# A change to a kernel

A Trainium2 kernel in raw Bass. Each change is traced through the code before it is run; then its result is given, and at the end why.

## The inputs

The reference program's inputs, by name, type and shape:

~~~text
L0_attn_x: float32 [4, 2048, 512]
L0_attn_w_in: float32 [512, 1024]
L0_attn_b_in: float32 [1024]
L0_attn_w_gx: float32 [8, 128, 64]
L0_attn_b_gx: float32 [512]
L0_attn_w_ga: float32 [8, 128, 64]
L0_attn_b_ga: float32 [512]
L0_attn_a_real_param: float32 [512]
L0_attn_a_imag_param: float32 [512]
L0_attn_w_out: float32 [1024, 512]
L0_attn_b_out: float32 [512]
L0_ffn_t_emb: float32 [4, 512]
L0_ffn_sw1: float32 [512, 1024]
L0_ffn_sb1: float32 [1024]
L0_ffn_sw3: float32 [512, 1024]
L0_ffn_sb3: float32 [1024]
L0_ffn_sw2: float32 [1024, 512]
L0_ffn_sb2: float32 [512]
L0_ffn_w1: float32 [8, 512, 512]
L0_ffn_b1: float32 [8, 512]
L0_ffn_w2: float32 [8, 512, 512]
L0_ffn_b2: float32 [8, 512]
~~~

## The kernel

This version passes the check below. Parts that the changes do not touch are left out, as marked.

~~~python
from contextlib import ExitStack
import math
import concourse.bass as bass
from concourse import mybir
F32 = mybir.dt.float32
F32R = mybir.dt.float32r
ALU = mybir.AluOpType
ACT = mybir.ActivationFunctionType
P = 128
B, S, D = 4, 2048, 512
N = B * S
DH = 1024
KC = D // P
HC = DH // P
T = 512
G = T // P
NT = N // T
# ... lines 18 to 23 left out
TWO_PI_SAFE = 6.283185
# ... lines 25 to 27 left out
def wait(eng, sem, n):
    if isinstance(n, int) and n <= 0:
        return
    eng.wait_ge(sem, n)
def after_wait(eng):
    eng.nop(nofuse=True)
def phase_a(nc, d, NT=NT):
    with ExitStack() as ctx:
        def sb(name, shape, dt=F32):
            return ctx.enter_context(nc.sbuf_tensor(name, shape, dt))
        def sem(name):
            return ctx.enter_context(nc.semaphore(name))
# ... lines 40 to 48 left out
        xh = sb("xh", [P, 2, KC, T])
# ... lines 50 to 52 left out
        gain = sb("gain", [P, KC, T])
        turns = sb("turns", [P, KC, T])
        frac = sb("frac", [P, KC, T])
        sin = sb("sin", [P, KC, T])
        cos = sb("cos", [P, KC, T])
        h = sb("h", [P, 2, KC, T])
# ... lines 59 to 68 stand in the diff
        a_imag = sb("a_imag", [P, KC])
        half_turn = sb("half_turn", [P, KC])
        sp = sb("sp", [P, 6, KC])
# ... lines 72 to 78 stand in the diff
        x_bn = sb("x_bn", [P, G, 6])
        x_mv = sb("x_mv", [P, G, 2])
# ... lines 81 to 84 left out
        psum = ctx.enter_context(nc.psum_tensor("psum_a", [P, 8, 512], F32))
        OUT0 = 4
        consts_loaded = sem("consts_loaded")
# ... lines 88 to 92 left out
        dve_consts = sem("dve_consts")
        dve_small = sem("dve_small")
        act_small = sem("act_small")
# ... lines 96 to 112 left out
        round_done = sem("round_done")
        frac_done = sem("frac_done")
# ... lines 115 to 128 stand in the diff
        h_done = sem("h_done")
        carry_done = sem("carry_done")
# ... lines 131 to 134 left out
        y_normed = sem("y_normed")
        x1_ready = sem("x1_ready")
# ... lines 137 to 142 stand in the diff
            return rows[bass.ds(t, 1)].rearrange("o p g d -> p (o g) d")
        def steps(eng, step):
            step(0)
            with eng.Fori(0, (NT - 2) // 2) as i:
# ... lines 147 to 149 left out
        def first(t):
            return isinstance(t, int) and t == 0
        def last(t):
            return isinstance(t, int) and t == LAST
        block = ctx.enter_context(nc.Block())
        @block.sync
        def _(sp_):
            sp_.dma_start(x_in[:], tile_of(x_rows, 0)).then_inc(xin_loaded, 16)
# ... lines 158 to 164 stand in the diff
            sp_.dma_start(x_res[:], tile_of(x_rows, 0)).then_inc(xres_loaded, 16)
            sp_.wait_ge(xn_done, G)
            sp_.dma_start(x_in[:], tile_of(x_rows, 1)).then_inc(xin_loaded, 16)
            def step(t):
                if not first(t):
# ... lines 170 to 175 left out
            def step_in(t):
                sp_.wait_ge(xn_done, G * (t + 2))
                after_wait(sp_)
                sp_.dma_start(x_in[:], tile_of(x_rows, t + 2)).then_inc(xin_loaded, 16)
# ... lines 180 to 189 stand in the diff
            sp_.dma_start(tile_of(x1_rows, LAST), x_res[:]).then_inc(x1_stored, 16)
            sp_.wait_ge(x1_stored, 16 * NT)
        @block.gpsimd
        def _(pool):
            pool.memset(neg_half[:], -0.5).then_inc(pool_consts, 1)
            pool.wait_ge(pool_consts, 1)
            def scales(mv, sc, small, n, done):
                after_wait(pool)
                pool.tensor_scalar(sc[:, 0], mv[:, :, 1], EPS, 1.0, ALU.add, ALU.mult).then_inc(small, 1)
                pool.tensor_scalar(sc[:, 1], mv[:, :, 0], -1.0, 0.0, ALU.mult, ALU.add).then_inc(small, 1)
# ... lines 200 to 203 left out
                pool.tensor_tensor(sc[:, 1], sc[:, 1], sc[:, 0], ALU.mult).then_inc(done, 1)
            def norm_x(t):
                pool.wait_ge(x_stats, G * (t + 1))
                wait(pool, xn_done, G * t)
                scales(x_mv[:], x_sc[:], x_small, 4 * t, x_small)
                pool.wait_ge(x_small, 4 * t + 4)
                wait(pool, transposed, G * t)
                after_wait(pool)
                for j in range(G):
                    pool.tensor_scalar(xn[:, j], x_in[:, j], x_sc[:, 0, j:j + 1], x_sc[:, 1, j:j + 1],
                                       ALU.mult, ALU.add).then_inc(xn_done, 1)
            def norm_y(t):
# ... lines 216 to 226 stand in the diff
            with pool.Fori(0, (NT - 2) // 2 - 1) as i:
                for u in range(2):
                    step(2 * i + (1 + u))
            step(NT - 3)
            step(NT - 2)
# ... lines 232 to 234 left out
        def _(pe):
            def transposes(t):
                for j in range(G):
                    pe.wait_ge(xn_done, G * t + j + 1)
                    if j < 2:
                        wait(pe, tanh_done, 2 * HC * t - 4 + 2 * j if not first(t) else 0)
                    else:
                        pe.wait_ge(xt_lo_done, G * t + j - 1)
                    for c in range(KC):
                        mm = pe.transpose(psum[:, j % 2, c * P:(c + 1) * P], xn[:, j, c * P:(c + 1) * P], ident[:])
                    mm.then_inc(transposed, 1)
            def project(t):
                for k, n in enumerate((0, 4, 1, 5, 2, 6, 3, 7)):
# ... lines 248 to 252 left out
                    for kc in range(KC):
                        w_hi = win_hi[:, kc, n * P:(n + 1) * P]
# ... lines 255 to 259 left out
            def gates(t):
                for n in range(HC):
# ... lines 262 to 265 left out
                    pe.matmul(psum[:, n % 4, :], wgate[:, n], xh[:, n // KC, n % KC],
                              start=True, stop=True).then_inc(gate_mm_done, 1)
            def out_project(t):
                for j in range(G):
# ... lines 270 to 282 stand in the diff
            project(0)
            gates(0)
            def step(t):
                if not last(t):
                    transposes(t + 1)
                if not first(t):
                    out_project(t - 1)
                if not last(t):
                    project(t + 1)
# ... lines 292 to 298 stand in the diff
        def _(act):
            act.wait_ge(win_loaded, 16)
# ... lines 301 to 309 stand in the diff
                for j in range(G):
                    act.wait_ge(transposed, G * t + j + 1)
                    if j == 0:
                        wait(act, win_done, HC * t)
                    act.activation(xt_hi[:, :, j * P:(j + 1) * P],
                                   psum[:, j % 2, :].rearrange("p (c q) -> p c q", c=KC),
                                   ACT.Copy).then_inc(xt_hi_done, 1)
            def xh_evacuate(t):
                for k, n in enumerate((0, 4, 1, 5, 2, 6, 3, 7)):
                    act.wait_ge(win_done, HC * t + k + 1)
                    wait(act, fwd_done, 2 * (KC * (t - 1) + k // 2 + 1))
                    act.activation(xh[:, n // KC, n % KC], psum[:, k % 4, :], ACT.Identity,
                                   bias=b_in[:, n:n + 1]).then_inc(xh_done, 1)
            def tanhs(t):
                for n in range(HC):
                    act.wait_ge(gate_mm_done, HC * t + n + 1)
                    wait(act, gain_done, KC * (t - 1) + n // 2 + 1)
                    wait(act, mag2_done, KC * t)
                    to = slice(64 * (n % 2), 64 * (n % 2) + 64)
                    act.activation(tanh_x[to, n // 2], psum[0:64, n % 4, :], ACT.Tanh,
                                   bias=b_gate[0:64, n:n + 1], scale=0.5).then_inc(tanh_done, 1)
                    act.activation(tanh_a[to, n // 2], psum[64:128, n % 4, :], ACT.Tanh,
                                   bias=b_gate[64:128, n:n + 1], scale=0.5).then_inc(tanh_done, 1)
# ... lines 333 to 339 stand in the diff
                    wait(act, scan_done, 2 * (KC * (t - 1) + c + 1))
                    act.activation(mag[:, c], tanh_a[:, c], ACT.Exp, bias=mag_k[:, c:c + 1],
# ... lines 342 to 356 stand in the diff
                    act.wait_ge(abs_done, KC * t + c + 1)
                    act.activation(cos[:, c], cos[:, c], ACT.Sin, bias=halfpi[:, 0:1],
                                   scale=-TWO_PI_SAFE).then_inc(cos_done, 1)
            def y_normalise(t):
                for j in range(G):
                    act.wait_ge(y_scaled, G * t + j + 1)
# ... lines 363 to 369 stand in the diff
                if not last(t):
                    xt_high(t + 1)
# ... lines 372 to 381 left out
        def _(dve):
            def x_statistics(t):
                dve.wait_ge(xin_loaded, 16 * (t + 1))
                wait(dve, x_stats, G * t)
                wait(dve, xn_done, G * t)
# ... lines 387 to 392 left out
            def xt_low(t):
                for j in range(G):
                    dve.wait_ge(xt_hi_done, G * t + j + 1)
                    at = slice(j * P, (j + 1) * P)
                    dve.tensor_tensor(xt_lo[:, :, at], psum[:, j % 2, :].rearrange("p (c q) -> p c q", c=KC),
# ... lines 398 to 411 stand in the diff
                dve.tensor_tensor(win_lo[:, kc], hw[:, kc], win_hi[:, kc].bitcast(F32),
                                  ALU.subtract).then_inc(win_lo_done, 1)
            small = [2]
            def link(ins):
                small[0] += 1
# ... lines 417 to 423 stand in the diff
            link(dve.reciprocal(sp[:, 3], sp[:, 2]))
            link(dve.tensor_tensor(sp[:, 3], sp[:, 3], sp[:, 1], ALU.mult))
            link(dve.tensor_tensor(sp[:, 4], sp[:, 3], sp[:, 3], ALU.mult))
            link(dve.tensor_scalar(sp[:, 5], sp[:, 4], 1 / 17, 1 / 15, ALU.mult, ALU.add))
# ... lines 428 to 430 left out
            link(dve.tensor_tensor(sp[:, 5], sp[:, 5], sp[:, 3], ALU.mult))
            link(dve.tensor_scalar(sp[:, 2], a_real[:], 0.0, 0.5, ALU.max, ALU.mult))
            link(dve.tensor_tensor(sp[:, 5], sp[:, 5], sp[:, 2], ALU.add))
            link(dve.tensor_scalar(mag_k[:], sp[:, 5], LOG_A_SCALE, None, ALU.mult))
# ... lines 435 to 450 stand in the diff
                for c in range(KC):
                    dve.wait_ge(round_done, KC * t + c + 1)
                    dve.scalar_tensor_tensor(frac[:, c], frac[:, c], MAGIC, turns[:, c],
                                             ALU.subtract, ALU.subtract).then_inc(frac_done, 1)
# ... lines 455 to 459 left out
            def gains(t):
                for c in range(KC):
                    dve.wait_ge(norm_done, KC * t + c + 1)
                    dve.scalar_tensor_tensor(gain[:, c], tanh_x[:, c], 1.0, gain[:, c],
                                             ALU.add, ALU.mult).then_inc(gain_done, 1)
                for c in range(KC):
# ... lines 466 to 488 stand in the diff
                dve.wait_ge(mag_done, KC * (t + 1))
                for c in range(KC):
                    for ri in range(2):
# ... lines 492 to 504 stand in the diff
                at = slice(t + 1, t + 2) if isinstance(t, int) else bass.ds(t + 1, 1)
                dve.tensor_scalar(carry[:], h[:, :, :, T - 1], keep[:, at], None, ALU.mult).then_inc(carry_done, 1)
            def y_stat(t, j):
                dve.wait_ge(out_done, G * t + j + 1)
                dve.bn_stats(y_bn[:, j], psum[:, OUT0 + j, :]).then_inc(y_bn_done, 1)
                dve.wait_ge(y_bn_done, G * t + j + 1)
                after_wait(dve)
                dve.bn_aggr(y_mv[:, j], y_bn[:, j]).then_inc(y_stats, 1)
            def y_add(t, j):
                dve.wait_ge(y_normed, G * t + j + 1)
                dve.wait_ge(xres_loaded, 16 * (t + 1))
                dve.tensor_tensor(x_res[:, j], psum[:, OUT0 + j, :], x_res[:, j], ALU.add).then_inc(x1_ready, 1)
            def finish(t):
                for j in range(G):
                    y_stat(t, j)
                    if j > 0:
                        y_add(t, j - 1)
                y_add(t, G - 1)
# ... lines 523 to 530 stand in the diff
                    finish(t - 1)
                if not (isinstance(t, int) and t >= NT - 2):
# ... lines 533 to 542 left out
def phase_b(nc, d, NQ=NE):
    with ExitStack() as ctx:
        def sb(name, shape, dt=F32):
            return ctx.enter_context(nc.sbuf_tensor(name, shape, dt))
        def sem(name):
            return ctx.enter_context(nc.semaphore(name))
# ... lines 549 to 552 left out
        w2_hi, w2_lo = sb("w2_hi", [P, 2, KC, D], F32R), sb("w2_lo", [P, 2, KC, D], F32R)
        stage = sb("stage", [P, RING, D])
        xt_hi, xt_lo = sb("fx_hi", [P, KC, T], F32R), sb("fx_lo", [P, KC, T], F32R)
        x1 = sb("x1_tile", [P, 2, G, D])
# ... lines 557 to 565 stand in the diff
        neg_half = sb("f_neg_half", [P, G])
        x_bn, x_mv, x_sc = sb("fx_bn", [P, G, 6]), sb("fx_mv", [P, G, 2]), sb("fx_sc", [P, 2, G])
        y_bn, y_mv, y_sc = sb("fy_bn", [P, G, 6]), sb("fy_mv", [P, G, 2]), sb("fy_sc", [P, 2, G])
        psum = ctx.enter_context(nc.psum_tensor("psum_b", [P, 8, 512], F32))
        HID0, OUT0 = 2, 4
        consts_loaded = sem("f_consts_loaded")
        pool_consts = sem("f_pool_consts")
        x1_loaded = [sem(f"f_x1_loaded{k}") for k in range(2)]
# ... lines 574 to 581 stand in the diff
        x_stats = sem("f_x_stats")
# ... lines 583 to 587 left out
        hid_mm_done = sem("f_hid_mm_done")
        act_done = sem("f_act_done")
        prod_done = sem("f_prod_done")
        hid_hi_done = sem("f_hid_hi_done")
# ... lines 592 to 598 stand in the diff
        y_scaled = sem("f_y_scaled")
        y_normed = sem("f_y_normed")
        x2_ready = sem("f_x2_ready")
        OLD, SHARED, NEW = range(3)
        kinds = [OLD] * KC + [SHARED] * (HS // P) + [NEW] * KC
        UN = len(kinds)
        starts = [sum(2 if x == SHARED else 1 for x in kinds[:k]) for k in range(UN + 1)]
        HM = starts[UN]
# ... lines 607 to 609 left out
        def rows_of(rows, q, hf):
            at = slice(hf * G, (hf + 1) * G)
# ... lines 612 to 625 left out
        def is_last(m):
            return isinstance(m, int) and m == 2 * NQ - 1
        def first(m):
            return isinstance(m, int) and m == 0
# ... lines 630 to 649 left out
        def _(sp):
# ... lines 651 to 654 left out
            def of_expert(j, k):
                src, kk = (w1d, k) if k < KC else (w2d, k - KC)
# ... lines 657 to 663 left out
                return d["sw2"].rearrange("(k p) n -> k p n", p=P)[half * KC + k - 2 * KC]
# ... lines 665 to 674 stand in the diff
                if n == 7:
                    sp.dma_start(x1[:, 1], rows_of(x1_rows, 0, 1)).then_inc(x1_loaded[1], 16)
            def step(m, q, hf, par):
                if not first(m):
                    sp.wait_ge(x2_ready, G * m)
                    after_wait(sp)
                    prev_q, prev_hf = (q, 0) if hf == 1 else (q - 1, 1)
                    sp.dma_start(rows_of(out_rows, prev_q, prev_hf), x1[:, 1 - hf]).then_inc(x2_stored[1 - hf], 16)
                    if not is_last(m):
                        n_stored = q + 1 if hf == 1 else q
                        sp.wait_ge(x2_stored[1 - hf], 16 * n_stored)
                        after_wait(sp)
# ... lines 687 to 697 stand in the diff
                        after_wait(sp)
                        load_piece(None, k % RING, of_expert(q + 2, k))
            steps(sp, step)
            sp.wait_ge(x2_ready, G * 2 * NQ)
            sp.dma_start(rows_of(out_rows, NQ - 1, 1), x1[:, 1]).then_inc(x2_stored[1], 16)
            for k in range(2):
                sp.wait_ge(x2_stored[k], 16 * NQ)
# ... lines 705 to 740 left out
        def _(pe):
            def transposes(m, js):
                for j in js:
                    pe.wait_ge(xn_done, G * m + j + 1)
                    wait(pe, xt_lo_done, G * m + j - 1)
                    for c in range(KC):
                        mm = pe.transpose(psum[:, j % 2, c * P:(c + 1) * P], xn[:, j % 2, c * P:(c + 1) * P],
                                          ident[:])
                    mm.then_inc(transposed, 1)
# ... lines 750 to 755 left out
            def hidden(m, par, k):
                kind = kinds[k]
                if kind == SHARED:
                    at = slice((k - KC) * P, (k - KC + 1) * P)
# ... lines 760 to 764 left out
                    pe.wait_ge(hid_lo_done, UN * m + k)
# ... lines 766 to 769 left out
                if kind == NEW and c == 0:
                    pe.wait_ge(act_done, UN * m + k)
                elif kind == NEW and c == 1:
                    pe.wait_ge(hid_lo_done, UN * m + k - 1)
                else:
# ... lines 775 to 781 stand in the diff
                else:
                    c = k if kind == OLD else k - (UN - KC)
# ... lines 784 to 805 stand in the diff
                for k in range(UN):
                    if first(m) and k in (0, 4, 8, 12):
                        pe.wait_ge(piece_lo_done, {0: 8, 4: 20, 8: 32, 12: 40}[k])
# ... lines 809 to 825 stand in the diff
            def xt_high(m, js):
                for j in js:
                    act.wait_ge(transposed, G * m + j + 1)
                    if j == 0:
                        wait(act, hid_mm_done, HM * m)
                    act.activation(xt_hi[:, :, j * P:(j + 1) * P],
                                   psum[:, j % 2, :].rearrange("p (c q) -> p c q", c=KC),
                                   ACT.Copy).then_inc(xt_hi_done, 1)
# ... lines 834 to 841 left out
            def activate(m, q, k):
                kind = kinds[k]
                act.wait_ge(hid_mm_done, HM * m + starts[k] + 1)
                if kind == SHARED:
                    wait(act, prod_done, (HS // P) * m + k - KC)
                    act.activation(gate[:], psum[:, HID0, :], ACT.Silu,
                                   bias=b_s1[:, k - KC:k - KC + 1]).then_inc(act_done, 1)
                else:
# ... lines 850 to 852 left out
                    at = slice(col, col + 1) if isinstance(col, int) else bass.ds(col, 1)
                    bank = psum[:, HID0 + c % 2, :]
                    after_wait(act)
                    act.activation(bank, bank, ACT.Gelu, bias=b_r1[:, at]).then_inc(act_done, 1)
            def hidden_high(m, k):
                kind = kinds[k]
                if kind == SHARED:
                    act.wait_ge(prod_done, (HS // P) * m + k - KC + 1)
                    bank = psum[:, HID0 + 1, :]
                else:
                    act.wait_ge(act_done, UN * m + k + 1)
                    bank = psum[:, HID0 + (k if kind == OLD else k - (UN - KC)) % 2, :]
                if k >= 2:
                    act.wait_ge(out_unit_done, (UN - 1) * m + k - 1)
                elif k == 1:
                    wait(act, out_done, G * m)
# ... lines 869 to 897 stand in the diff
        def _(dve):
            def x_statistics(m, q, hf):
                dve.wait_ge(x1_loaded[hf], 16 * (q + 1))
                wait(dve, x_stats, G * m)
                wait(dve, xn_done, G * m)
# ... lines 903 to 908 left out
            def xt_low(m, js):
                for j in js:
                    dve.wait_ge(xt_hi_done, G * m + j + 1)
                    at = slice(j * P, (j + 1) * P)
                    dve.tensor_tensor(xt_lo[:, :, at], psum[:, j % 2, :].rearrange("p (c q) -> p c q", c=KC),
                                      xt_hi[:, :, at].bitcast(F32), ALU.subtract).then_inc(xt_lo_done, 1)
# ... lines 915 to 920 left out
            def product(m, k):
                if kinds[k] != SHARED:
                    return
                bank = psum[:, HID0 + 1, :]
                dve.wait_ge(hid_mm_done, HM * m + starts[k] + 2)
                dve.wait_ge(act_done, UN * m + k + 1)
                dve.scalar_tensor_tensor(bank, bank, b_s3[:, k - KC:k - KC + 1], gate[:], ALU.add,
                                         ALU.mult).then_inc(prod_done, 1)
            def hidden_low(m, k):
                kind = kinds[k]
                bank = psum[:, HID0 + (1 if kind == SHARED else (k if kind == OLD else k - (UN - KC)) % 2), :]
# ... lines 932 to 942 stand in the diff
                dve.bn_aggr(y_mv[:, j], y_bn[:, j]).then_inc(y_stats, 1)
# ... lines 944 to 984 stand in the diff
def lay_out(inputs):
    import numpy as np
    def rows(w):
        return np.ascontiguousarray(w.reshape(-1, P, w.shape[-1]).transpose(1, 0, 2))
# ... lines 989 to 992 left out
    return {
        "x": np.ascontiguousarray(a["attn_x"].reshape(N, D)),
        "w_in": rows(a["attn_w_in"]),
        "b_in": cols(a["attn_b_in"]),
        "w_gate": np.ascontiguousarray(np.concatenate([a["attn_w_gx"], a["attn_w_ga"]], axis=2).transpose(1, 0, 2)),
        "b_gate": np.ascontiguousarray(gate_b),
# ... lines 999 to 1005 stand in the diff
        "b_s3": cols(a["ffn_sb3"]),
# ... lines 1007 to 1013 stand in the diff
    phase_a(nc, d)
# ... lines 1015 to 1025 left out
~~~

## The check

Each version is built for the chip and then run in the instruction-level simulator with its race detector on. The run must end, and the outputs must be finite and agree with the reference within bounds. A version can fail by a data race, a semaphore race, a deadlock, NaN or inf, wrong values, a read of memory that it has not written, or a refusal by the build. The simulator fills memory that was never written with NaN and refuses most reads of bytes that still belong to an earlier tile.

## Change 1, to the kernel above

~~~diff
--- before.py
+++ after.py
@@ -59,10 +59,11 @@
         cross = sb("cross", [P, 2, KC, T])
         ones = sb("ones", [P, T])
         ident = sb("ident", [P, P])
-        bout_row = sb("bout_row", [1, D])
-        bout_hi = sb("bout_hi", [1, D], F32R)
-        bout_lo = sb("bout_lo", [1, D], F32R)
-        ones_row = sb("ones_row", [1, P], F32R)
+        bout_raw = sb("bout_raw", [2, D])
+        bout_hi = sb("bout_hi", [2, D], F32R)
+        bout = sb("bout", [2, D], F32R)
+        low_row = sb("low_row", [2, 1])
+        ones_row = sb("ones_row", [2, P], F32R)
         b_in = sb("b_in", [P, HC])
         b_gate = sb("b_gate", [P, HC])
         a_real = sb("a_real", [P, KC])
@@ -72,7 +73,6 @@
         mag_k = sb("mag_k", [P, KC])
         mag2_k = sb("mag2_k", [P, KC])
         halfpi = sb("halfpi", [P, 1])
-        ln_half = sb("ln_half", [P, 1])
         keep = sb("keep", [P, NT + 1])
         carry = sb("carry", [P, 2, KC])
         neg_half = sb("neg_half", [P, G])
@@ -115,14 +115,18 @@
         mag_done = sem("mag_done")
         mag2_done = sem("mag2_done")
         z_done = sem("z_done")
-        log_done = sem("log_done")
         norm_done = sem("norm_done")
         gain_done = sem("gain_done")
         sin_done = sem("sin_done")
         abs_done = sem("abs_done")
         cos_done = sem("cos_done")
         gsin_done = sem("gsin_done")
+        gcos_done = sem("gcos_done")
+        cross_done = sem("cross_done")
+        cross_pool_done = sem("cross_pool_done")
         fwd_mul_done = sem("fwd_mul_done")
+        back_cross_done = sem("back_cross_done")
+        back_pool_done = sem("back_pool_done")
         fwd_done = sem("fwd_done")
         scan_done = sem("scan_done")
         back_mul_done = sem("back_mul_done")
@@ -137,6 +141,7 @@
         x_rows = d["x"].rearrange("(t g p) d -> t p g d", g=G, p=P)
         x1_rows = d["x1"].rearrange("(t g p) d -> t p g d", g=G, p=P)
         LAST = NT - 1
+        POOL_CHUNKS, DVE_CHUNKS = (0, 1), (2, 3)
         def tile_of(rows, t):
             if isinstance(t, int):
                 return rows[t]
@@ -158,7 +163,7 @@
             sp_.dma_start(h[:].rearrange("p a c t -> p (a c t)"),
                           d["w_in"].rearrange("p k n -> p (k n)")).then_inc(win_loaded, 16)
             for dst, src in ((b_in, "b_in"), (b_gate, "b_gate"), (a_real, "a_real"), (a_imag, "a_imag"),
-                             (ident, "ident"), (bout_row, "b_out")):
+                             (ident, "ident"), (bout_raw, "b_out"), (low_row, "low_row")):
                 sp_.dma_start(dst[:], d[src]).then_inc(consts_loaded, 16)
             sp_.dma_start(wgate[:], d["w_gate"]).then_inc(consts_loaded, 16)
             sp_.dma_start(wout[:], d["w_out"]).then_inc(wout_loaded, 16)
@@ -180,10 +185,10 @@
             step_in(0)
             with sp_.Fori(0, (NT - 2) // 2 - 1) as i:
                 for u in range(2):
+                    step_in(2 * i + (1 + u))
                     step(2 * i + (1 + u))
-                    step_in(2 * i + (1 + u))
+            step_in(NT - 3)
             step(NT - 3)
-            step_in(NT - 3)
             step(NT - 2)
             step(LAST)
             sp_.wait_ge(x1_ready, G * NT)
@@ -216,11 +221,26 @@
                 for j in range(G):
                     pool.wait_ge(y_stats, G * t + j + 1)
                     scales(y_mv[:, j:j + 1], y_sc[:, :, j:j + 1], y_small, 3 * (G * t + j), y_scaled)
+            def both(plane, c):
+                return plane[:, c:c + 1, :].to_broadcast([P, 2, T])
+            def cross_products(t):
+                for c in POOL_CHUNKS:
+                    pool.wait_ge(gsin_done, KC * t + c + 1)
+                    wait(pool, h_done, 2 * KC * t)
+                    pool.tensor_tensor(cross[:, :, c], xh[:, :, c], both(turns, c), ALU.mult).then_inc(
+                        cross_pool_done, 1)
+            def back_cross_products(t):
+                for c in POOL_CHUNKS:
+                    pool.wait_ge(scan_done, 2 * (KC * t + c + 1))
+                    pool.tensor_tensor(cross[:, :, c], h[:, :, c], both(sin, c), ALU.mult).then_inc(
+                        back_pool_done, 1)
             norm_x(0)
             norm_x(1)
             def step(t):
+                cross_products(t)
                 if not first(t):
                     norm_y(t - 1)
+                back_cross_products(t)
                 if not (isinstance(t, int) and t >= NT - 2):
                     norm_x(t + 2)
             step(0)
@@ -270,13 +290,12 @@
                     if j == 0:
                         pe.wait_ge(h_done, 2 * KC * (t + 1))
                     bank = psum[:, OUT0 + j, :]
-                    pe.matmul(bank, ones_row[:], bout_hi[:], start=True, stop=False)
-                    pe.matmul(bank, ones_row[:], bout_lo[:], start=False, stop=False)
+                    pe.matmul(bank, ones_row[:], bout[:], start=True, stop=False)
                     for k in range(HC):
                         mm = pe.matmul(bank, h[:, k // KC, k % KC, j * P:(j + 1) * P], wout[:, k],
                                        start=False, stop=(k == HC - 1))
                     mm.then_inc(out_done, 1)
-            pe.wait_ge(consts_loaded, 16 * 7)
+            pe.wait_ge(consts_loaded, 16 * 8)
             transposes(0)
             pe.wait_ge(win_hi_done, KC)
             pe.wait_ge(win_lo_done, KC)
@@ -292,7 +311,7 @@
                     gates(t + 1)
                 if first(t):
                     pe.wait_ge(wout_loaded, 16)
-                    pe.wait_ge(dve_consts, 5)
+                    pe.wait_ge(dve_consts, 4)
             steps(pe, step)
             out_project(LAST)
         @block.scalar
@@ -301,9 +320,9 @@
             hw = h[:].rearrange("p a c t -> p (a c t)").rearrange("p (k n) -> p k n", k=KC)
             for kc in range(KC):
                 act.activation(win_hi[:, kc], hw[:, kc], ACT.Copy).then_inc(win_hi_done, 1)
-            act.wait_ge(consts_loaded, 16 * 7)
+            act.wait_ge(consts_loaded, 16 * 8)
             act.activation(sp[:, 0], a_real[:], ACT.Abs).then_inc(act_small, 1)
-            act.activation(bout_hi[:], bout_row[:], ACT.Copy).then_inc(act_small, 1)
+            act.activation(bout_hi[:], bout_raw[:], ACT.Copy).then_inc(act_small, 1)
             act.wait_ge(act_small, 2)
             act.activation(sp[:, 1], sp[:, 0], ACT.Exp, scale=-1.0).then_inc(act_small, 1)
             def xt_high(t):
@@ -333,7 +352,7 @@
             def exps(t):
                 for c in range(KC):
                     act.wait_ge(tanh_done, 2 * HC * t + 4 * (c + 1))
-                    wait(act, gsin_done, 2 * KC * t)
+                    wait(act, gcos_done, KC * t)
                     act.activation(gain[:, c], tanh_a[:, c], ACT.Exp, bias=mag2_k[:, c:c + 1],
                                    scale=mag2_k[:, c:c + 1]).then_inc(mag2_done, 1)
                 for c in range(KC):
@@ -342,15 +361,11 @@
                                    scale=mag_k[:, c:c + 1]).then_inc(mag_done, 1)
                 for c in range(KC):
                     act.wait_ge(z_done, KC * t + c + 1)
-                    act.activation(gain[:, c], gain[:, c], ACT.Ln, scale=-1.0).then_inc(log_done, 1)
-                for c in range(KC):
-                    act.wait_ge(log_done, KC * t + c + 1)
-                    act.activation(gain[:, c], gain[:, c], ACT.Exp, bias=ln_half[:, 0:1],
-                                   scale=0.5).then_inc(norm_done, 1)
+                    act.activation(gain[:, c], gain[:, c], ACT.Sqrt, scale=-0.25).then_inc(norm_done, 1)
             def sines(t):
                 for c in range(KC):
                     act.wait_ge(frac_done, KC * t + c + 1)
-                    wait(act, back_mul_done, 2 * (KC * (t - 1) + c + 1))
+                    wait(act, back_mul_done, KC * t)
                     act.activation(sin[:, c], frac[:, c], ACT.Sin, scale=-TWO_PI_SAFE).then_inc(sin_done, 1)
                     act.activation(cos[:, c], frac[:, c], ACT.Abs).then_inc(abs_done, 1)
                 for c in range(KC):
@@ -363,7 +378,7 @@
                     act.activation(psum[:, OUT0 + j, :], psum[:, OUT0 + j, :], ACT.Identity,
                                    bias=y_sc[:, 1, j:j + 1], scale=y_sc[:, 0, j:j + 1]).then_inc(y_normed, 1)
             xt_high(0)
-            act.wait_ge(dve_consts, 5)
+            act.wait_ge(dve_consts, 4)
             xh_evacuate(0)
             tanhs(0)
             def step(t):
@@ -398,14 +413,13 @@
                                       xt_hi[:, :, at].bitcast(F32), ALU.subtract).then_inc(xt_lo_done, 1)
             dve.memset(ones[:], 1.0).then_inc(dve_consts, 1)
             dve.memset(halfpi[:], math.pi / 2).then_inc(dve_consts, 1)
-            dve.memset(ln_half[:], math.log(0.5)).then_inc(dve_consts, 1)
             dve.memset(carry[:], 0.0).then_inc(carry_done, 1)
             dve.memset(keep[:], 1.0).then_inc(dve_small, 1)
             dve.wait_ge(dve_small, 1)
             dve.memset(keep[:, 0:NT + 1:TPB], 0.0).then_inc(dve_small, 1)
             x_statistics(0)
             dve.wait_ge(dve_consts, 1)
-            dve.tensor_copy(ones_row[:], ones[0:1, 0:P]).then_inc(dve_consts, 1)
+            dve.tensor_copy(ones_row[:], ones[0:2, 0:P]).then_inc(dve_consts, 1)
             hw = h[:].rearrange("p a c t -> p (a c t)").rearrange("p (k n) -> p k n", k=KC)
             for kc in range(KC):
                 dve.wait_ge(win_hi_done, kc + 1)
@@ -417,7 +431,8 @@
                 ins.then_inc(dve_small, 1)
                 dve.wait_ge(dve_small, small[0])
             dve.wait_ge(act_small, 3)
-            link(dve.tensor_tensor(bout_lo[:], bout_row[:], bout_hi[:].bitcast(F32), ALU.subtract))
+            link(dve.scalar_tensor_tensor(bout[:], bout_hi[:].bitcast(F32), low_row[:, 0:1], bout_raw[:],
+                                          ALU.mult, ALU.add))
             link(dve.tensor_scalar(b_gate[:], b_gate[:], 0.5, None, ALU.mult))
             link(dve.tensor_scalar(half_turn[:], a_imag[:], 1 / (4 * math.pi), None, ALU.mult))
             link(dve.tensor_scalar(sp[:, 2], sp[:, 1], 2.0, None, ALU.add))
@@ -435,16 +450,17 @@
             dve.tensor_scalar(mag2_k[:], sp[:, 5], 2 * LOG_A_SCALE, None, ALU.mult).then_inc(dve_consts, 1)
             x_statistics(1)
             xt_low(0)
-            def phases(t):
+            def turn_sums(t):
                 for c in range(KC):
                     dve.wait_ge(tanh_done, 2 * HC * t + 4 * (c + 1))
-                    wait(dve, fwd_mul_done, 2 * (KC * (t - 1) + c + 1))
+                    wait(dve, fwd_mul_done, KC * t)
                     dve.tensor_scalar(turns[:, c], tanh_a[:, c], half_turn[:, c:c + 1], half_turn[:, c:c + 1],
                                       ALU.mult, ALU.add).then_inc(inc_done, 1)
                 for c in range(KC):
                     dve.wait_ge(inc_done, KC * t + c + 1)
                     dve.tensor_tensor_scan(turns[:, c], ones[:], turns[:, c], 0.0,
                                            ALU.mult, ALU.add).then_inc(turns_done, 1)
+            def fractions(t):
                 for c in range(KC):
                     dve.wait_ge(turns_done, KC * t + c + 1)
                     dve.tensor_scalar(frac[:, c], turns[:, c], MAGIC, None, ALU.add).then_inc(round_done, 1)
@@ -466,23 +482,29 @@
                     dve.wait_ge(gain_done, KC * t + c + 1)
                     dve.wait_ge(sin_done, KC * t + c + 1)
                     dve.tensor_tensor(turns[:, c], gain[:, c], sin[:, c], ALU.mult).then_inc(gsin_done, 1)
-                    dve.wait_ge(cos_done, KC * t + c + 1)
-                    dve.tensor_tensor(frac[:, c], gain[:, c], cos[:, c], ALU.mult).then_inc(gsin_done, 1)
             def both(plane, c):
                 return plane[:, c:c + 1, :].to_broadcast([P, 2, T])
             def rotate_products(t):
-                for c in range(KC):
-                    dve.wait_ge(gsin_done, 2 * (KC * t + c + 1))
-                    wait(dve, h_done, 2 * (KC * (t - 1) + c + 1))
-                    dve.tensor_tensor(cross[:, :, c], xh[:, :, c], both(turns, c), ALU.mult).then_inc(fwd_mul_done, 1)
-                    dve.wait_ge(fwd_mul_done, 2 * (KC * t + c) + 1)
+                for n, c in enumerate(DVE_CHUNKS):
+                    dve.wait_ge(gsin_done, KC * (t + 1))
+                    wait(dve, h_done, 2 * KC * t)
+                    dve.tensor_tensor(cross[:, :, c], xh[:, :, c], both(turns, c), ALU.mult).then_inc(cross_done, 1)
+                for c in range(KC):
+                    dve.wait_ge(cos_done, KC * t + c + 1)
+                    dve.tensor_tensor(frac[:, c], gain[:, c], cos[:, c], ALU.mult).then_inc(gcos_done, 1)
+                for n, c in enumerate(DVE_CHUNKS + POOL_CHUNKS):
+                    if c in DVE_CHUNKS:
+                        dve.wait_ge(cross_done, len(DVE_CHUNKS) * t + n + 1)
+                    else:
+                        dve.wait_ge(cross_pool_done, len(POOL_CHUNKS) * t + n - len(DVE_CHUNKS) + 1)
+                    dve.wait_ge(gcos_done, KC * t + c + 1)
                     dve.tensor_tensor(xh[:, :, c], xh[:, :, c], both(frac, c), ALU.mult).then_inc(fwd_mul_done, 1)
             def recur(t):
                 wait(dve, out_done, G * t)
                 if first(t):
                     dve.wait_ge(win_lo_done, KC)
                 for c in range(KC):
-                    dve.wait_ge(fwd_mul_done, 2 * (KC * t + c + 1))
+                    dve.wait_ge(fwd_mul_done, KC * t + (DVE_CHUNKS + POOL_CHUNKS).index(c) + 1)
                     dve.tensor_tensor(h[:, 0, c], xh[:, 0, c], cross[:, 1, c], ALU.add).then_inc(fwd_done, 1)
                     dve.tensor_tensor(h[:, 1, c], xh[:, 1, c], cross[:, 0, c], ALU.subtract).then_inc(fwd_done, 1)
                 dve.wait_ge(carry_done, t + 1)
@@ -492,13 +514,17 @@
                         dve.wait_ge(fwd_done, 2 * (KC * t + c) + ri + 1)
                         dve.tensor_tensor_scan(h[:, ri, c], mag[:, c], h[:, ri, c], carry[:, ri, c:c + 1],
                                                ALU.mult, ALU.add).then_inc(scan_done, 1)
-                for c in range(KC):
+                for n, c in enumerate(DVE_CHUNKS):
                     dve.wait_ge(scan_done, 2 * (KC * t + c + 1))
-                    dve.tensor_tensor(cross[:, :, c], h[:, :, c], both(sin, c), ALU.mult).then_inc(back_mul_done, 1)
-                    dve.wait_ge(back_mul_done, 2 * (KC * t + c) + 1)
+                    dve.tensor_tensor(cross[:, :, c], h[:, :, c], both(sin, c), ALU.mult).then_inc(back_cross_done, 1)
+                for n, c in enumerate(DVE_CHUNKS + POOL_CHUNKS):
+                    if c in DVE_CHUNKS:
+                        dve.wait_ge(back_cross_done, len(DVE_CHUNKS) * t + n + 1)
+                    else:
+                        dve.wait_ge(back_pool_done, len(POOL_CHUNKS) * t + n - len(DVE_CHUNKS) + 1)
                     dve.tensor_tensor(h[:, :, c], h[:, :, c], both(cos, c), ALU.mult).then_inc(back_mul_done, 1)
-                for c in range(KC):
-                    dve.wait_ge(back_mul_done, 2 * (KC * t + c + 1))
+                for n, c in enumerate(DVE_CHUNKS + POOL_CHUNKS):
+                    dve.wait_ge(back_mul_done, KC * t + n + 1)
                     dve.tensor_tensor(h[:, 0, c], h[:, 0, c], cross[:, 1, c], ALU.subtract).then_inc(h_done, 1)
                     dve.tensor_tensor(h[:, 1, c], h[:, 1, c], cross[:, 0, c], ALU.add).then_inc(h_done, 1)
                 dve.wait_ge(h_done, 2 * KC * (t + 1))
@@ -523,8 +549,9 @@
             def step(t):
                 if not last(t):
                     xt_low(t + 1)
-                phases(t)
+                turn_sums(t)
                 norms(t)
+                fractions(t)
                 gains(t)
                 rotate_products(t)
                 if not first(t):
@@ -557,9 +584,12 @@
         xn = sb("fxn", [P, 2, D])
         gate = sb("gate", [P, T])
         hid_hi, hid_lo = sb("hid_hi", [P, 2, T], F32R), sb("hid_lo", [P, 2, T], F32R)
-        bias = sb("bias", [P, D])
-        brow = sb("brow", [3, D])
-        bsel = sb("bsel", [3, P])
+        brow_raw = sb("brow_raw", [6, D])
+        brow_hi = sb("brow_hi", [6, D], F32R)
+        brow = sb("brow", [6, D], F32R)
+        bsel_raw = sb("bsel_raw", [6, P])
+        bsel = sb("bsel", [6, P], F32R)
+        low_rows = sb("low_rows", [6, 1])
         ident = sb("f_ident", [P, P])
         b_s1, b_s3 = sb("b_s1", [P, HS // P]), sb("b_s3", [P, HS // P])
         b_r1 = sb("b_r1", [P, (NE + 1) * KC])
@@ -574,8 +604,9 @@
         x2_stored = [sem(f"f_x2_stored{k}") for k in range(2)]
         piece_loaded = [sem(f"f_piece_loaded{k}") for k in range(RING)]
         brow_loaded = sem("f_brow_loaded")
-        bias_mm_done = sem("f_bias_mm_done")
-        bias_done = sem("f_bias_done")
+        bsel_done = sem("f_bsel_done")
+        brow_hi_done = sem("f_brow_hi_done")
+        brow_done = sem("f_brow_done")
         piece_hi_done = sem("f_piece_hi_done")
         piece_lo_done = sem("f_piece_lo_done")
         x_bn_done = sem("f_x_bn_done")
@@ -592,7 +623,6 @@
         hid_lo_done = sem("f_hid_lo_done")
         out_unit_done = sem("f_out_unit_done")
         out_done = sem("f_out_done")
-        y_biased = sem("f_y_biased")
         y_bn_done = sem("f_y_bn_done")
         y_stats = sem("f_y_stats")
         y_small = sem("f_y_small")
@@ -665,10 +695,11 @@
             sources = ([of_expert(0, k) for k in range(8)] + [of_shared(0, k) for k in range(12)]
                        + [of_shared(1, k) for k in range(12)] + [of_expert(1, k) for k in range(8)])
             sp.dma_start(x1[:, 0], rows_of(x1_rows, 0, 0)).then_inc(x1_loaded[0], 16)
-            for dst, src in ((ident, "ident"), (bsel, "bsel"), (b_s1, "b_s1"), (b_s3, "b_s3"), (b_r1, "b_r1")):
+            for dst, src in ((ident, "ident"), (bsel_raw, "bsel"), (low_rows, "low_rows"), (b_s1, "b_s1"), (b_s3, "b_s3"), (b_r1, "b_r1")):
                 sp.dma_start(dst[:], d[src]).then_inc(consts_loaded, 16)
-            sp.dma_start(brow[0:1, :], d["b_s2"]).then_inc(consts_loaded, 16)
-            sp.dma_start(brow[1:3, :], d["b_r2"][0:2]).then_inc(brow_loaded, 16)
+            for at in (0, 3):
+                sp.dma_start(brow_raw[at:at + 1, :], d["b_s2"]).then_inc(consts_loaded, 16)
+                sp.dma_start(brow_raw[at + 1:at + 3, :], d["b_r2"][0:2]).then_inc(brow_loaded, 16)
             for n in range(NF):
                 wait(sp, piece_lo_done, n - RING + 1)
                 load_piece(n, n % RING, sources[n])
@@ -687,11 +718,12 @@
                         next_q, next_hf = (q + 1, 0) if hf == 1 else (q, 1)
                         sp.dma_start(x1[:, next_hf], rows_of(x1_rows, next_q, next_hf)).then_inc(
                             x1_loaded[next_hf], 16)
-                if hf == 0 and not first(m):
-                    sp.wait_ge(bias_mm_done, q)
+                if hf == 0 and not (isinstance(q, int) and q == NQ - 1):
+                    sp.wait_ge(brow_done, q + 1)
                     after_wait(sp)
-                    rows = d["b_r2"][q:q + 2] if isinstance(q, int) else d["b_r2"][bass.ds(q, 2)]
-                    sp.dma_start(brow[1:3, :], rows).then_inc(brow_loaded, 16)
+                    rows = d["b_r2"][q + 1:q + 3] if isinstance(q, int) else d["b_r2"][bass.ds(q + 1, 2)]
+                    for at in (0, 3):
+                        sp.dma_start(brow_raw[at + 1:at + 3, :], rows).then_inc(brow_loaded, 16)
                 if hf == 1 and not (isinstance(q, int) and q == NQ - 1):
                     for k in range(8):
                         sp.wait_ge(piece_lo_done, 8 * q + (NF + k - RING + 1))
@@ -775,7 +807,7 @@
                     wait(pe, hid_lo_done, UN * m + k - 1)
                 split_product(psum[:, HID0 + c % 2, :], w1_hi[:, slot], w1_lo[:, slot],
                               slice(c * P, (c + 1) * P))
-            def output(m, par, k):
+            def output(m, q, par, k, js=range(G)):
                 kind = kinds[k]
                 if kind == SHARED:
                     w_hi, w_lo = sw2_hi[:, k - KC], sw2_lo[:, k - KC]
@@ -784,22 +816,23 @@
                     slot = par if kind == OLD else 1 - par
                     w_hi, w_lo = w2_hi[:, slot, c], w2_lo[:, slot, c]
                 pe.wait_ge(hid_lo_done, UN * m + k + 1)
-                for j in range(G):
+                for j in js:
+                    at = slice(j * P, (j + 1) * P)
+                    bank = psum[:, OUT0 + j, :]
                     if k == 0:
                         wait(pe, x2_ready, G * (m - 1) + j + 1)
-                    at = slice(j * P, (j + 1) * P)
-                    bank = psum[:, OUT0 + j, :]
-                    pe.matmul(bank, hid_hi[:, k % 2, at], w_hi, start=(k == 0), stop=False)
+                        if j == 0:
+                            pe.wait_ge(brow_done, q + 1)
+                        pe.matmul(bank, bsel[:], brow[:], start=True, stop=False)
+                    pe.matmul(bank, hid_hi[:, k % 2, at], w_hi, start=False, stop=False)
                     pe.matmul(bank, hid_hi[:, k % 2, at], w_lo, start=False, stop=False)
                     mm = pe.matmul(bank, hid_lo[:, k % 2, at], w_hi, start=False, stop=(k == UN - 1))
                     if k == UN - 1:
                         mm.then_inc(out_done, 1)
                     elif j == G - 1:
                         mm.then_inc(out_unit_done, 1)
-            def bias_product(q):
-                pe.wait_ge(brow_loaded, 16 * (q + 1))
-                pe.matmul(psum[:, 0, :], bsel[:], brow[:], start=True, stop=True).then_inc(bias_mm_done, 1)
-            pe.wait_ge(consts_loaded, 16 * 6)
+            pe.wait_ge(consts_loaded, 16 * 8)
+            pe.wait_ge(bsel_done, 1)
             transposes(0, range(G))
             def step(m, q, hf, par):
                 pe.wait_ge(xt_lo_done, G * (m + 1))
@@ -809,17 +842,17 @@
                     elif k == UN - KC and hf == 0 and not first(m):
                         pe.wait_ge(piece_lo_done, 8 * q + NF)
                     if k == UN - 1 and not is_last(m):
-                        if hf == 0:
-                            pe.wait_ge(bias_done, q + 1)
                         transposes(m + 1, (0, 1))
                     hidden(m, par, k)
                     if k > 0:
-                        output(m, par, k - 1)
-                    if k == 7 and hf == 0:
-                        bias_product(q)
+                        output(m, q, par, k - 1)
+                output(m, q, par, UN - 1, (0, 1))
                 if not is_last(m):
-                    transposes(m + 1, (2, 3))
-                output(m, par, UN - 1)
+                    transposes(m + 1, (2,))
+                output(m, q, par, UN - 1, (2,))
+                if not is_last(m):
+                    transposes(m + 1, (3,))
+                output(m, q, par, UN - 1, (3,))
             steps(pe, step)
         @block.scalar
         def _(act):
@@ -869,29 +902,33 @@
                 else:
                     wait(act, out_unit_done, (UN - 1) * m)
                 act.activation(hid_hi[:, k % 2], bank, ACT.Copy).then_inc(hid_hi_done, 1)
+            def bias_rows_high(q):
+                act.wait_ge(brow_loaded, 32 * (q + 1))
+                act.activation(brow_hi[:], brow_raw[:], ACT.Copy).then_inc(brow_hi_done, 1)
             def y_normalise(m, js):
                 for j in js:
                     act.wait_ge(y_scaled, G * m + j + 1)
                     bank = psum[:, OUT0 + j, :]
                     act.activation(bank, bank, ACT.Identity, bias=y_sc[:, 1, j:j + 1],
                                    scale=y_sc[:, 0, j:j + 1]).then_inc(y_normed, 1)
-            act.wait_ge(consts_loaded, 16 * 6)
+            act.wait_ge(consts_loaded, 16 * 8)
             xt_high(0, range(G))
+            act.activation(bsel[:], bsel_raw[:], ACT.Copy).then_inc(bsel_done, 1)
+            bias_rows_high(0)
             pieces_high(0, 0, 0, 0, -1)
             def step(m, q, hf, par):
                 if not first(m):
-                    y_normalise(m - 1, (0, 1))
+                    y_normalise(m - 1, (0,))
                 for k in range(UN):
-                    if k == UN - 1 and not is_last(m):
-                        act.wait_ge(hid_mm_done, HM * (m + 1))
-                        xt_high(m + 1, (0, 1))
                     activate(m, q, k)
                     hidden_high(m, k)
                     if k == 0 and not first(m):
-                        y_normalise(m - 1, (2, 3))
+                        y_normalise(m - 1, (1, 2, 3))
                     pieces_high(m, q, hf, par, k)
+                    if k == 4 and hf == 1 and not is_last(m):
+                        bias_rows_high(q + 1)
                 if not is_last(m):
-                    xt_high(m + 1, (2, 3))
+                    xt_high(m + 1, range(G))
             steps(act, step)
             y_normalise(2 * NQ - 1, range(G))
         @block.vector
@@ -932,11 +969,15 @@
                 dve.wait_ge(hid_hi_done, UN * m + k + 1)
                 dve.tensor_tensor(hid_lo[:, k % 2], bank, hid_hi[:, k % 2].bitcast(F32),
                                   ALU.subtract).then_inc(hid_lo_done, 1)
+            def bias_rows(q):
+                dve.wait_ge(brow_hi_done, q + 1)
+                if not (isinstance(q, int) and q == 0):
+                    dve.wait_ge(out_unit_done, 2 * (UN - 1) * q - (UN - 1) + 1)
+                dve.scalar_tensor_tensor(brow[:], brow_hi[:].bitcast(F32), low_rows[:, 0:1], brow_raw[:],
+                                         ALU.mult, ALU.add).then_inc(brow_done, 1)
             def y_stat(m, j):
                 bank = psum[:, OUT0 + j, :]
                 dve.wait_ge(out_done, G * m + j + 1)
-                dve.tensor_tensor(bank, bank, bias[:], ALU.add).then_inc(y_biased, 1)
-                dve.wait_ge(y_biased, G * m + j + 1)
                 dve.bn_stats(y_bn[:, j], bank).then_inc(y_bn_done, 1)
                 dve.wait_ge(y_bn_done, G * m + j + 1)
                 after_wait(dve)
@@ -944,41 +985,32 @@
             def y_add(m, hf, j):
                 dve.wait_ge(y_normed, G * m + j + 1)
                 dve.tensor_tensor(x1[:, hf, j], psum[:, OUT0 + j, :], x1[:, hf, j], ALU.add).then_inc(x2_ready, 1)
-            dve.wait_ge(consts_loaded, 16 * 6)
+            dve.wait_ge(consts_loaded, 16 * 8)
             x_statistics(0, 0, 0)
             xt_low(0, range(G))
+            bias_rows(0)
             pieces_low(0, 0, 0, 0, -1)
             def step(m, q, hf, par):
                 prev = 1 - hf
                 if not first(m):
-                    y_stat(m - 1, 0)
-                    y_stat(m - 1, 1)
+                    for j in range(G):
+                        y_stat(m - 1, j)
                     y_add(m - 1, prev, 0)
-                    y_stat(m - 1, 2)
-                    y_add(m - 1, prev, 1)
                 for k in range(UN):
-                    if k == UN - 1 and not is_last(m):
-                        xt_low(m + 1, (0, 1))
                     product(m, k)
                     hidden_low(m, k)
                     if k == 0 and not first(m):
-                        y_stat(m - 1, 3)
-                        y_add(m - 1, prev, 2)
-                        y_add(m - 1, prev, 3)
+                        for j in range(1, G):
+                            y_add(m - 1, prev, j)
                     pieces_low(m, q, hf, par, k)
-                    if k == 8 and hf == 0:
-                        dve.wait_ge(bias_mm_done, q + 1)
-                        dve.tensor_copy(bias[:], psum[:, 0, :]).then_inc(bias_done, 1)
-                        if first(m):
-                            dve.wait_ge(bias_done, 1)
+                    if k == 4 and hf == 1 and not is_last(m):
+                        bias_rows(q + 1)
                     if k == 10 and not is_last(m):
                         x_statistics(m + 1, q if hf == 0 else q + 1, 1 - hf)
                 if not is_last(m):
-                    xt_low(m + 1, (2, 3))
+                    xt_low(m + 1, range(G))
             steps(dve, step)
             for j in range(G):
-                if j == 0:
-                    dve.wait_ge(bias_done, NQ)
                 y_stat(2 * NQ - 1, j)
             for j in range(G):
                 y_add(2 * NQ - 1, 1, j)
@@ -999,7 +1031,8 @@
         "a_real": cols(a["attn_a_real_param"]),
         "a_imag": cols(a["attn_a_imag_param"]),
         "w_out": rows(a["attn_w_out"]),
-        "b_out": np.ascontiguousarray(a["attn_b_out"].reshape(1, D)),
+        "b_out": np.ascontiguousarray(np.stack([a["attn_b_out"]] * 2)),
+        "low_row": np.array([[0.0], [-1.0]], np.float32),
         "ident": np.eye(P, dtype=np.float32),
         "sw1": a["ffn_sw1"], "sw3": a["ffn_sw3"], "sw2": a["ffn_sw2"], "w1": a["ffn_w1"], "w2": a["ffn_w2"],
         "b_s1": cols(a["ffn_sb1"]),
@@ -1007,7 +1040,8 @@
         "b_s2": np.ascontiguousarray(a["ffn_sb2"].reshape(1, D)),
         "b_r1": cols(np.concatenate([a["ffn_b1"][-j % NE] for j in range(NE + 1)])),
         "b_r2": np.ascontiguousarray(np.stack([a["ffn_b2"][-j % NE] for j in range(NE + 1)])),
-        "bsel": np.repeat(np.array([[1.0], [0.5], [0.5]], np.float32), P, axis=1),
+        "bsel": np.repeat(np.array([[1.0], [0.5], [0.5]] * 2, np.float32), P, axis=1),
+        "low_rows": np.repeat(np.array([[0.0], [-1.0]], np.float32), 3, axis=0),
     }
 def sandwich(nc, d):
     d["x1"] = nc.dram_tensor("x1_rows", (N, D), F32).ap()
~~~

### Trace

1. Hunks in order.
- Phase A constants: `bout_raw`, `bout_hi`, `bout` and `ones_row` get two rows, `low_row` is new, `ln_half` goes.
- Semaphores: `log_done` goes; `gcos_done`, `cross_done`, `cross_pool_done`, `back_cross_done`, `back_pool_done` come.
- Sync: one more constant load; `step_in` moves ahead of `step`.
- Pool: `cross_products` and `back_cross_products` for chunks 0 and 1.
- PE: one K=2 bias matmul; `consts_loaded` 8, `dve_consts` 4.
- ACT: `Sqrt` replaces Ln and Exp; new waits in `exps` and `sines`.
- DVE: `phases` splits around `norms`; rotation work is divided by chunk.
- Phase B: the bias moves into the output accumulation through `bsel[6,P]` and `brow[6,D]`; `bias`, `bias_mm_done`, `bias_done` and `y_biased` go; transposes, xt and y steps are reordered.
- Host arrays follow the new shapes.

2. Constant counts, phase A. Seven small loads plus `wgate` give 8×16, matching `16 * 8`. `dve_consts` counts `ones`, `halfpi`, `ones_row`, `mag2_k`: 4. The `bout` link precedes the `mag2_k` increment on DVE, so PE's wait for 4 covers `bout`.

3. Bias value. Row 0 is 0·hi+raw, rounded to F32R; row 1 is raw−hi. Two ones rows sum hi+lo. DVE reads `low_row` after `act_small` 3, which ACT raises only after all eight constants. Value and order hold.

4. Does `Sqrt` change the gain? The old form was exp(0.5·ln(−z)+ln 0.5), which is 0.5·sqrt(−z). The new one is sqrt(−0.25z), the same. A positive z would already have given NaN through Ln.

5. Can `gain` be overwritten too early? At t=1 `exps` waits `gcos_done` 4, the last gain reader of tile 0. The gsin reads come earlier, and DVE waited for `gsin_done` `KC * (t + 1)` before gcos. Covered.

6. Pool `cross_products(t)` reads `xh[:, :, c]` and `turns[c]` with no wait on `xh_done`. Is `xh` there? `gsin_done` needs `sin_done`, hence `frac_done`, `turns_done` and `tanh_done` of tile t. ACT evacuates all of `xh` before its tanhs, and its queue is strict FIFO. Readers of `xh` next: DVE's in-place `xh` multiply waits `cross_pool_done`; at t=0, n=2 gives 1 and n=3 gives 2; at t=5, 11 and 12. The ACT overwrite waits `fwd_done`, which follows that multiply. Closed.

7. Is `turns` rewritten under Pool? `turn_sums(t)` waits `fwd_mul_done` 4t. All four multiplies of t−1 include the two that waited for Pool. This also releases `frac`.

8. `cross` itself. Pool's forward write waits `h_done` 8t, so tile t−1's last readers are done. Its back write waits `scan_done` 2(4t+c+1); the ri=1 scan waits `fwd_done` 2(4t+c)+2, so both additions reading `cross` for c have finished. DVE's in-place `h` multiply waits `back_pool_done` 2t+1 and 2t+2. The final additions wait `back_mul_done` 4t+n+1 in the same (2,3,0,1) order, and recur's `.index(c) + 1` gives 3,4,1,2, which is right.

9. `sin` and `cos`. `sines(t)` now waits `back_mul_done` 4t: all multiplies by `cos`, and behind them both engines' products with `sin`. Pool reads `sin` for chunks 0 and 1 after already meeting `gsin_done`.

10. Deadlock in phase A? Pool order is cross(t), norm_y(t−1), back_cross(t), norm_x(t+2). DVE order is gains(t), rotate(t), finish(t−1), x_statistics, recur(t). Rotate needs cross(t), finish needs norm_y(t−1), recur's back part needs back_cross(t); each comes in turn. `norms` before `fractions` needs ACT to run `exps` before `sines`; those calls are left out, so that order is not shown.

11. Sync reorder with 16 tiles: `step_in` runs 0, then 1..12 in the loop, then 13, which loads tile 15. `step_in(t)` needs `norm_x(t+1)`, issued in Pool's step t−1, which does not need sync's `step(t)`. No cycle.

12. Phase B counts. Six loads plus two of `b_s2` give 8. `brow_loaded` rises 32 per q; ACT waits 32(q+1). The next pair is issued only after `brow_done` q+1, so `brow_raw` and `brow_hi` are both released, and no later pair can fill the count. Rows q+1..q+2 stop at index NE for q=NQ−2, within NE+1 rows. The loop peel of the last q is left out; the guard assumes a Python integer there.

13. Is `brow` rewritten while PE reads it? `kinds` has 4+8+4 units if HS is 1024, as the twelve pieces per half indicate, so UN=16. For q=1 the wait is 30−15+1=16: 15 units of m=0, then unit 0 of m=1, whose increment is on its j=3 matmul. That follows all four `brow` reads of m=1. For q=2 it is 46, unit 0 of m=3. DVE reaches it at k=4, when PE can already have run output 0. Closed.

14. Accumulation: for k=0 the bias matmul has `start=True` and the rest False, one group per bank, one bank per j. The Trainium skill's PSUM page has the first matmul clear the bits and later ones add, so the bias is kept. Operands are both F32R with K=6 at partition 0. PE waits `bsel_done` and `brow_done` first.

15. Removed waits. `bias_done` guarded bank 0 before transposes; bank 0 now holds only transposes. ACT's removed `hid_mm_done` wait remains inside `xt_high` for j=0.

16. Deadlock at a tile's end? PE does transposes 0,1, hidden 15, output 14, output 15 for j=0,1, then transpose 2, waiting `xt_lo_done` 4(m+1)+1. DVE leaves its loop after `hidden_low` 15 and runs `xt_low` j=0, fed by ACT's `xt_high`, which waits only for `transposed` and hidden 15. Transpose 3 waits for j=1 likewise. The four `y_stat` calls then wait for `out_done`, all raised before PE's next step. `y_add` 0 meets ACT's y_normalise of 0; 1..3 follow unit 0 on both engines. PE's output 0 waits x2_ready after them, while hidden 1 does not need it. No cycle.

17. Space, phase B: the new tensors total 7172 bytes against 4608, growth of 2564. RING is left out, so the total cannot be formed, though weights alone are large; this remains a modest build risk.

18. Weighing: no fault found. The riskiest access is Pool's product over `cross` and `h`, closed by `dve.wait_ge(back_pool_done, ...)` and Pool's `scan_done` wait. Residual doubt lies in space and in the left-out ACT order. The forecast is that it should pass.

Verdict before the run: it passes the check (chance of passing: 80 in 100).

### Result

The version deadlocked.

~~~text
DeadlockException: Deadlock detected!
simulate(): machine quiescent with 29 timeline(s) still parked — deadlock:
  core 0 I-10937: parked on SemWait { wait: SyncWait { sync_type: semaphore, id: 175, ant_name: Some("f_xt_hi_done"), wait_mode: sem_ge_imm, wait_value: Some(1), wait_reg: None }, receive_overhead_ns: 7 }
  core 0 I-3575: parked on SemWait { wait: SyncWait { sync_type: semaphore, id: 169, ant_name: Some("f_piece_lo_done"), wait_mode: sem_ge_imm, wait_value: Some(1), wait_reg: None }, receive_overhead_ns: 0 }
  core 0 I-3959: parked on SemWait { wait: SyncWait { sync_type: semaphore, id: 174, ant_name: Some("f_transposed"), wait_mode: sem_ge_imm, wait_value: Some(1), wait_reg: None }, receive_overhead_ns: 8 }
[cut]
~~~

## Trying a fix

Three printed waits of phase B stand at 1. ACT is parked on `f_transposed`, in `xt_high(0, range(G))`; DVE on `f_xt_hi_done`, in `xt_low(0, range(G))`; and sync on `f_piece_lo_done`, which its first load loop reaches at n = `RING`. The rest of the message is cut. No transpose has completed. PE runs `pe.wait_ge(bsel_done, 1)` before `transposes(0, range(G))`, but ACT raises `bsel_done` only after `xt_high(0, range(G))`, which needs those transposes. Each waits for the other, and DVE and sync follow. The change added both the wait and the late increment. The transposes do not read `bsel`; the first reader is the bias matmul in `output` at k = 0. A repair can let the transposes run before the wait. Moving the ACT copy earlier would also do, but moving the wait keeps it tied to its reader. `brow_done` is already waited for there.

~~~diff
--- before.py
+++ after.py
@@ -833,6 +833,6 @@
                         mm.then_inc(out_unit_done, 1)
             pe.wait_ge(consts_loaded, 16 * 8)
+            transposes(0, range(G))
             pe.wait_ge(bsel_done, 1)
-            transposes(0, range(G))
             def step(m, q, hf, par):
                 pe.wait_ge(xt_lo_done, G * (m + 1))
~~~

PE now feeds ACT's four `xt_high` copies, DVE's `xt_low` releases transposes 2 and 3, and ACT then writes `bsel` before any bias matmul. No count or buffer size changes. The recount of `brow_done`, `brow_loaded` and the tile's end finds no further cycle. The remaining risk is a second fault that the start-up deadlock hid: the left-out loop peeling decides whether the last bias-row load stays in bounds, and the reordered steps of phase B have not yet run. Chance of passing: 85 in 100.

The patched version passed the check.

The run confirms that the wait's place before the transposes was the fault and that no second fault stops the check; the patched version was not run on a chip. The patch cures the cycle and keeps every part of the change. `hidden` at k = 0 still stands behind the `bsel_done` wait without reading `bsel`.

## Why change 1 failed

The deciding rule comes from the code: an increment queued behind a wait cannot release the engine that has to satisfy that wait, where that engine satisfies it only afterwards. Before the change PE went from `pe.wait_ge(consts_loaded, 16 * 6)` straight to the transposes: `bsel` came by DMA, and `consts_loaded` covered it. A chip would hang too (not run), because the Trainium skill's PSUM page says ScalarE queues are strict FIFO.

The trace in hindsight. Step 14 stopped short: "PE waits `bsel_done` and `brow_done` first" is true, but it took the wait as protection for the operand and never asked where ACT makes the increment or what stands before it. Step 16 tested phase B for deadlock only at a tile's end, and no step ran phase B's startup, although the printed hunks show both sides of it.

Step 1 listed `bsel` but not `bsel_done`, though that semaphore is new. Step 18's "no fault found" was false; its riskiest access in phase A was closed soundly but was not where the danger lay. The counts in steps 2, 12 and 17 hold on recount. Step 16's finding at a tile's end agrees with the run of the patched version, which passed.

To carry over. When a change adds a wait to an engine's queue, at startup or later, find the instruction that increments it and read every wait ahead of that instruction on its own in-order queue; none may need what the waiting engine does only afterwards.
